# A change to a kernel

A Trainium2 kernel in raw Bass. Each change is traced through the code before it is run; then its result is given, and at the end why.

## The inputs

The reference program's inputs, by name, type and shape:

~~~text
x: float32 [32, 100, 128]
ctx_1024: float32 [32, 1444, 128]
mask_BxS_bf1: bool [32, 100]
L0_xattn_W_q: float32 [128, 128]
L0_xattn_W_k: float32 [128, 128]
L0_xattn_W_v: float32 [128, 128]
L0_xattn_W_o: float32 [128, 128]
L0_ffn_gate_w: float32 [128, 8]
L0_ffn_w1: float32 [8, 128, 512]
L0_ffn_w2: float32 [8, 512, 128]
~~~

## The kernel

This version passes the check below. Parts that the changes do not touch are left out, as marked.

~~~python
from contextlib import ExitStack
import math
import numpy as np
import concourse.bass as bass
from concourse import mybir
F32 = mybir.dt.float32
F32R = mybir.dt.float32r
U8 = mybir.dt.uint8
U32 = mybir.dt.uint32
I32 = mybir.dt.int32
ALU = mybir.AluOpType
ACT = mybir.ActivationFunctionType
AX = mybir.AxisListType
P = 128
HEADS = 16
EPS = 1e-5
CLIP = 50.0
TOP = 2
def xattn_moe(nc, x, ctx, mask, W_q, W_k, W_v, W_o, gate_w, w1, w2, out):
    B, SQ, D = x.shape
    SK = ctx.shape[1]
    E, _, F = w1.shape
    DH = D // HEADS
    TILES = -(-SK // P)
    FULL = SK // P
    TAIL = SK - FULL * P
    GROUPS = 4
    HG = HEADS // GROUPS
    GQ = HG * SQ
# ... lines 30 to 42 stand in the diff
    KEYS = [cols.stop - cols.start for cols in KEY_COLS]
    SCALE = 1.0 / math.sqrt(DH)
# ... lines 45 to 48 left out
    QB = 4
    NQ = QB * SQ
    QSTEPS = B // QB
    DVE_NORMS = 4
    FC = F // P
    CAP = B * SQ
    ROW = D + 2
    TOKEN, HOME, WEIGHT = 0, D, D + 1
    NB = 8
    YCHUNKS = 8
    YB = B // YCHUNKS
    YPOOL = YB // 4
# ... lines 61 to 90 stand in the diff
        engine.sem_inc(told, 1)
    es = ExitStack()
    with es:
        def sb(name, shape, dt=F32):
            return es.enter_context(nc.sbuf_tensor(name, shape, dt))
        def ps(name, shape):
            return es.enter_context(nc.psum_tensor(name, shape, F32))
        def sem(name):
            return es.enter_context(nc.semaphore(name))
        ident = sb("ident", [P, P])
# ... lines 101 to 105 left out
        mask_rows = sb("mask_rows", [B, SQ])
        mask_f = sb("mask_f", [SQ, B])
        w_turned = sb("w_turned", [P, 4, P])
# ... lines 109 to 112 left out
        xT = xT_and_ctx[:, 0:B * SQ]
# ... lines 114 to 116 left out
        ctxT = sb("ctxT", [P, TILES * P])
        k_full = sb("k_full", [P, KSTEPS, KC * P])
        q_full = sb("q_full", [P, SQ])
        k_hi = sb("k_hi", [P, TILES * P], F32R)
        k_lo = sb("k_lo", [P, TILES * P], F32R)
# ... lines 122 to 131 stand in the diff
        attnT = sb("attnT", [P, SQ])
# ... lines 133 to 135 left out
        rows = sb("rows", [SQ, TOP, ROW])
        zT = sb("zT", [P, SQ])
        gate_sb = sb("gate_sb", [P, E])
        logits = sb("logits", [SQ, E])
# ... lines 140 to 149 left out
        chosen = sb("chosen", [SQ, E])
        place = sb("place", [SQ, E])
# ... lines 152 to 155 left out
        base = sb("base", [SQ, E])
        before = sb("before", [SQ, SQ])
        ones = sb("ones", [SQ, SQ])
# ... lines 159 to 179 left out
        tile_in = [values[:, n * ROW:(n + 1) * ROW] for n in range(NB)]
        tile_out = [ctx_nat[1][:, n, :] for n in range(NB)]
        tile_home = [sb(f"tile_home{n}", [P, 1], U32) for n in range(NB)]
# ... lines 183 to 195 stand in the diff
        ctx_turned = sem("ctx_turned")
        ctxT_ready = sem("ctxT_ready")
        keys_projected = sem("keys_projected")
        mask_cast = sem("mask_cast")
        mask_in_psum = sem("mask_in_psum")
        mask_ready = sem("mask_ready")
        cleared = sem("cleared")
        ident_ready = sem("ident_ready")
        o_cleared = sem("o_cleared")
# ... lines 205 to 212 left out
        xT_in_psum = sem("xT_in_psum")
        xT_ready = sem("xT_ready")
        q_spread = sem("q_spread")
        q_stack_cleared = sem("q_stack_cleared")
        q_hi_ready = sem("q_hi_ready")
# ... lines 218 to 224 stand in the diff
        k_stacked = [sem(f"k_stacked{k}") for k in range(KSTEPS)]
        scores_ready = sem("scores_ready")
        exp_ready = sem("exp_ready")
        probs_ready = sem("probs_ready")
        pv_done = sem("pv_done")
# ... lines 230 to 247 left out
        place_ready = sem("place_ready")
# ... lines 249 to 265 left out
        tileT_ready = sem("tileT_ready")
# ... lines 267 to 280 left out
        dve_passed = sem("dve_passed")
# ... lines 282 to 287 stand in the diff
                engine.wait_ge(y_loaded[c], 16 * TOP)
                arithmetic.tensor_tensor(x_all[:, cols, :], x_all[:, cols, :], y_all[0][:, cols, :], ALU.add
                                         ).then_inc(first_added, 1)
                engine.wait_ge(first_added, c + 1)
# ... lines 292 to 295 left out
        def _(sp):
            def load_ctx(b, p):
                sp.dma_start(ctx_nat[p][:, 0:FULL, :],
                             ctx[b, 0:FULL * P, :].rearrange("(p t) d -> p t d", t=FULL)
                             ).then_inc(ctx_loaded[p], 16)
                sp.dma_start(ctx_nat[p][0:TAIL, FULL, :], ctx[b, FULL * P:SK, :]
                             ).then_inc(ctx_loaded[p], 16)
            for n, w in enumerate((W_q, W_k, W_v, W_o)):
                sp.dma_start(w_nat[:, n, :], w).then_inc(w_loaded, 16)
# ... lines 305 to 310 left out
            sp.dma_start(gate_sb[:], gate_w).then_inc(gate_loaded, 16)
# ... lines 312 to 316 left out
            def stack_keys(p, b):
                for k in range(KSTEPS):
                    sp.wait_ge(k_split, KSTEPS * b + k + 1)
# ... lines 320 to 397 left out
        def _(pool):
# ... lines 399 to 457 left out
            def route(f):
# ... lines 459 to 461 left out
                for k in range(TOP):
                    nc.gpsimd.indirect_dma_start(
                        out=expert_rows[0:E * CAP, :], out_offset=bass.IndirectOffsetOnAxis(ap=row_atu[:, k:k + 1], axis=0),
                        in_=rows[:, k, :], in_offset=None).then_inc(rows_sent, 16)
# ... lines 466 to 492 left out
        def _(pe):
            def turn_ctx(into, p, k):
                for j in range(KC):
                    n = P if k * KC + j < FULL else TAIL
                    last = nc.tensor.transpose(into[:, j * P:j * P + n], ctx_nat[p][0:n, k * KC + j, :],
                                               ident[0:n, 0:n])
                return last
# ... lines 500 to 510 stand in the diff
                                            w_turned[:, WV, :], start=True, stop=True)
                return last
            def turn_tokens(into, r):
                pe.wait_ge(normed_ready, QB * (r + 1))
                for j in range(QB):
# ... lines 516 to 565 stand in the diff
                last.then_inc(scores_ready, 1)
# ... lines 567 to 600 stand in the diff
            pe.wait_ge(q_stacked, QD)
            pe.wait_ge(k_stacked[0], KD)
            score_chunk(0, 0)
            def attend(i, p, b, last_one):
                for c in range(CHUNKS):
                    if c + 1 < CHUNKS:
# ... lines 607 to 613 stand in the diff
                        pe.wait_ge(q_stacked, QD * (b + 2))
# ... lines 615 to 628 stand in the diff
                                pe.wait_ge(o_cleared, 1)
# ... lines 630 to 636 stand in the diff
            with pe.Fori(1, B // 2 - 1) as i:
                attend(i, 0, 2 * i, False)
                attend(i, 1, 2 * i + 1, False)
            attend(B // 2 - 1, 0, B - 2, False)
# ... lines 641 to 658 stand in the diff
                pe.wait_ge(w1_ready, t + 1)
# ... lines 660 to 666 stand in the diff
            def down(t, n):
                expert = pe.value_load(table[0:1, 0, bass.ds(t, 1)], min_val=0, max_val=E - 1)
                pe.wait_ge(hidden_ready, t + 1)
# ... lines 670 to 676 stand in the diff
            turn_tile(0, 0, 0)
            def tile(t, n, i):
                if not (isinstance(t, int) and t == NT - 1):
# ... lines 680 to 690 left out
        @block.scalar
# ... lines 692 to 726 stand in the diff
            for step, (name, k) in enumerate(ALONE):
# ... lines 728 to 749 stand in the diff
            attend(1)
            with act.Fori(1, B // 2 - 1) as i:
                attend(2 * i)
                attend(2 * i + 1)
# ... lines 754 to 772 stand in the diff
                if not (isinstance(t, int) and t == NT - 1):
# ... lines 774 to 780 left out
            tile(NT - 1, 0)
# ... lines 782 to 820 stand in the diff
                    dve.wait_ge(x_loaded[r], 16)
                for b in range(r * QB, (r + 1) * QB):
                    ins = nc.vector.bn_stats(stats[:, b, :], x_all[:, b, :])
                ins.then_inc(stats_ready, 1)
# ... lines 825 to 827 left out
                ins.then_inc(moments_ready, 1)
            def first_norm(r):
                dve.wait_ge(rstd_ready, r + 1)
                for j in range(QB):
                    b = r * QB + j
                    nc.vector.tensor_scalar(normed[r][:, j, :], x_all[:, b, :], moments[:, b, 0:1],
                                            rstd[:, b:b + 1], ALU.subtract, ALU.mult).then_inc(normed_ready, 1)
            dve.wait_ge(mask_loaded, 16)
            nc.vector.tensor_copy(mask_rows[:], mask_u8[:]).then_inc(mask_cast, 1)
# ... lines 837 to 842 left out
            for r in range(2, QSTEPS):
# ... lines 844 to 854 stand in the diff
            nc.vector.tensor_copy(first_row[:], base_i[0:1, :]).then_inc(ids_step, 1)
            nc.vector.tensor_copy(home[:], home_i[:]).then_inc(homes_next, 1)
            nc.vector.tensor_copy(tile_no[:], tile_i[:]).then_inc(ids_step, 1)
# ... lines 858 to 871 stand in the diff
                for h in range(2):
                    dst = attn[:].rearrange("q (g s h d) -> q s h g d", g=GROUPS, s=2, h=2)[:, :, h, :, :]
                    r = rden[:].rearrange("q (s h) g -> q s h g", s=2)[:, :, h, :]
# ... lines 875 to 891 stand in the diff
                carry_wait(dve, dve_passed)
                nc.vector.bn_aggr(moments1[:], stats1[:]).then_inc(moments1_ready, 1)
            def norm_tokens(f):
# ... lines 895 to 897 left out
                for k in range(TOP):
# ... lines 899 to 908 stand in the diff
                carry_wait(dve, dve_passed)
                nc.vector.max_index(top_at[:], top8[:], logits[:]).then_inc(top_at_ready, 1)
                nc.vector.tensor_tensor(gate_diff[:], top8[:, 1:2], top8[:, 0:1], ALU.subtract
                                        ).then_inc(gate_diff_ready, 1)
            def pick(f):
# ... lines 914 to 916 left out
                nc.vector.tensor_tensor(picks[:], expert_ids[:].unsqueeze(1).broadcast_to([SQ, TOP, E]),
                                        top_atf[:].unsqueeze(2).broadcast_to([SQ, TOP, E]), ALU.is_equal
# ... lines 919 to 933 stand in the diff
                dve.wait_ge(weight_ready, f + 1)
                nc.vector.tensor_tensor(rows[:, 1, WEIGHT:WEIGHT + 1], rows[:, 0, WEIGHT:WEIGHT + 1], gate_exp[:],
                                        ALU.mult).then_inc(weights_ready, 1)
                dve.wait_ge(place_of_ready, f + 1)
# ... lines 938 to 952 stand in the diff
                        take_sums(b - 1)
                    if c >= 1:
# ... lines 955 to 968 stand in the diff
# ... lines 969 to 974 left out
# ... lines 975 to 981 stand in the diff
                    pick(B - 1)
            step = 0
            def chain(ins):
                nonlocal step
# ... lines 986 to 992 stand in the diff
            chain(nc.vector.tensor_copy(tiles_of[:], tiles_s[:]))
            nc.vector.tensor_scalar(unused[:], tiles_of[:], -1.0, float(CAP // P), ALU.mult, ALU.add
# ... lines 995 to 1021 left out
            def take_home(t, n, i):
                dve.wait_ge(tile_loaded[n], 16 * (i + 1))
                if not isinstance(t, int) or t >= NB:
                    dve.wait_ge(y_sent[n], 16 * i)
# ... lines 1026 to 1032 stand in the diff
                if not (isinstance(t, int) and t == NT - 1):
# ... lines 1034 to 1068 left out
~~~

## The check

Each version is built for the chip and then run in the instruction-level simulator with its race detector on. The run must end, and the outputs must be finite and agree with the reference within bounds. A version can fail by a data race, a semaphore race, a deadlock, NaN or inf, wrong values, a read of memory that it has not written, or a refusal by the build. The simulator fills memory that was never written with NaN and refuses most reads of bytes that still belong to an earlier tile.

## Change 1, to the kernel above

~~~diff
--- before.py
+++ after.py
@@ -30,13 +30,14 @@
     PAIRS = HEADS // 2
     VW = 2 * DH + 1
     PQ = 2 * SQ
-    CB = 3
-    CHUNKS = TILES * GROUPS // CB
-    RING = 8
-    LAST_CHUNK = [(t * GROUPS + GROUPS - 1) // CB for t in range(TILES)]
+    UNITS = [3, 2, 3, 2, 3, 2, 3, 2, 2, 2] * 2
+    CHUNKS = len(UNITS)
+    FIRST_UNIT = [sum(UNITS[:c]) for c in range(CHUNKS)]
+    RING = CHUNKS // 2
+    RING_UNITS = FIRST_UNIT[RING]
+    SB0, SB1 = 3, 2
     HALVES = 2 * TILES
-    LAG = 2
-    HALF_AT = [4 * (h // 6) + LAG + (2, 2, 2, 4, 4, 4)[h % 6] for h in range(HALVES)]
+    HALF_AT = [5, 5, 6, 6, 8, 8] + [10] * 6 + [12, 15, 15, 15, 18, 18, 20, 20] + [22] * 4
     KC = 4
     KSTEPS = TILES // KC
     KEY_COLS = [slice(k * KC * P, min((k + 1) * KC * P, SK)) for k in range(KSTEPS)]
@@ -61,30 +62,37 @@
     NOWHERE = 1 << 20
     NT = (TOP * B * SQ + E * (P - 1)) // P
     assert (NT - 1) % NB == 0 and CAP % P == 0
-    assert CHUNKS == 16 and TILES == 12 and B % 2 == 0 and D == P
+    assert sum(UNITS) == TILES * GROUPS and 2 * RING_UNITS == TILES * GROUPS
+    assert max(UNITS[0::2]) <= SB0 and max(UNITS[1::2]) <= SB1
+    assert TILES == 12 and B % 2 == 0 and D == P
     PREPARE = [("query", 0)]
     for k in range(KSTEPS):
         PREPARE += [("turn", k), ("key", k)]
     PREPARE += [("value", k) for k in range(KSTEPS)]
     FINISH = [("heads", 0), ("queries", 0), ("project", 0), ("tokens", 0), ("gate", 0), ("rank", 0)]
-    STEPS = (PREPARE[1:7] + FINISH[:3] + PREPARE[:1] + PREPARE[7:8] + FINISH[3:5] + PREPARE[8:] + FINISH[5:])
+    STEPS = [("turn", 0), ("turn", 1), ("key", 0), ("key", 1), ("heads", 0), ("query", 0), ("queries", 0),
+             ("turn", 2), ("project", 0), ("key", 2), ("value", 0), ("tokens", 0), ("gate", 0), ("value", 1),
+             ("value", 2), ("rank", 0)]
+    STEP_AT = [0, 1, 2, 4, 4, 5, 8, 8, 9, 10, 12, 12, 13, 14, 17, 19]
     IN_LAST = [s in FINISH for s in STEPS]
     ALONE = PREPARE[7:9] + [("first query", n) for n in range(2)] + PREPARE[9:]
     FIRST_STEPS = [s if s in PREPARE else ("norm", QSTEPS - len(FINISH) + FINISH.index(s)) for s in STEPS]
-    assert len(STEPS) == CHUNKS and QSTEPS - len(FINISH) == 2
-    PROJECTED, GATED = STEPS.index(("project", 0)), STEPS.index(("gate", 0))
-    def scratch_step(b, c):
-        if isinstance(b, int) and b == B - 1:
-            c = sum(IN_LAST[:c])
-        return len(STEPS) * b + len(ALONE) + c
+    assert len(STEPS) == len(STEP_AT) and len(STEPS) % 2 == 0 and QSTEPS - len(FINISH) == 2
+    PROJECTED, GATED = [STEP_AT[STEPS.index((name, 0))] for name in ("project", "gate")]
+    def scratch_step(b, n):
+        return len(STEPS) * b + len(ALONE) + n
+    def scratch_use(b, n):
+        use = len(ALONE) + n
+        return use % 2, len(STEPS) // 2 * b + use // 2
     def planned(b, c):
-        if isinstance(b, int) and b == 0:
-            return FIRST_STEPS[c]
-        if isinstance(b, int) and b == B - 1 and not IN_LAST[c]:
-            return None, 0
-        return STEPS[c]
-    def last_tile(c):
-        return (c * CB + CB - 1) // GROUPS
+        first = isinstance(b, int) and b == 0
+        last = isinstance(b, int) and b == B - 1
+        steps = [n for n in range(len(STEPS)) if STEP_AT[n] == c and (not last or IN_LAST[n])]
+        return [((FIRST_STEPS if first else STEPS)[n], sum(IN_LAST[:n]) if last else n) for n in steps]
+    def chunk_of(unit):
+        return max(c for c in range(CHUNKS) if FIRST_UNIT[c] <= unit)
+    def last_tile_under(c):
+        return (FIRST_UNIT[c] + UNITS[c] - 1 - RING_UNITS) // GROUPS
     def later(b, least=1):
         return not isinstance(b, int) or b >= least
     def carry_wait(engine, told):
@@ -122,10 +130,10 @@
         k_stack = [sb(f"k_stack{p}", [P, GROUPS, TILES * P], F32R) for p in range(2)]
         v_both = sb("v_both", [P, 2, TILES, PAIRS, VW])
         v_ones = [v_both[:, p, :, :, :] for p in range(2)]
-        probs = sb("probs", [P, RING, CB, GQ])
-        first_normed = probs[0:SQ, 0, :, :].rearrange("q m c -> q (m c)")[:, 0:2 * QB * D].rearrange(
+        probs = sb("probs", [P, RING_UNITS, GQ])
+        first_normed = probs[0:SQ, 0:3, :].rearrange("q m c -> q (m c)")[:, 0:2 * QB * D].rearrange(
             "q (n j d) -> q n j d", n=2, j=QB)
-        w_nat = probs[:, 1, :, :].rearrange("p m c -> p (m c)")[:, 0:4 * P].rearrange("p (n c) -> p n c", n=4)
+        w_nat = probs[:, 3:5, :].rearrange("p m c -> p (m c)")[:, 0:4 * P].rearrange("p (n c) -> p n c", n=4)
         o_raw = sb("o_raw", [P, GQ])
         rden = sb("rden", [SQ, 4, GROUPS])
         attn = sb("attn", [SQ, D])
@@ -183,13 +191,16 @@
         w1_tile = ctxT[:, 0:2 * F].rearrange("p (n f) -> p n f", n=2)
         tileT = ctxT[:, 2 * F:2 * F + 2 * P].rearrange("p (n r) -> p n r", n=2)
         hiddenT = k_full[:, 0:2, :].rearrange("p n (c r) -> p n c r", c=FC)
-        y_all = [probs[0:SQ].rearrange("p r m q -> p (r m q)")[:, 0:B * D].rearrange("q (b d) -> q b d", b=B),
+        y_all = [probs[0:SQ].rearrange("p u q -> p (u q)")[:, 0:B * D].rearrange("q (b d) -> q b d", b=B),
                  xT_and_ctx[0:SQ, 0:E * F].rearrange("q (b d) -> q b d", b=B)]
         expert_rows = nc.dram_tensor("expert_rows", [E * CAP + P, ROW], F32, kind="Internal").ap()
         outputs = nc.dram_tensor("expert_outputs", [TOP * B * SQ, D], F32, kind="Internal").ap()
-        scores = ps("scores", [P, 2, CB, 512])
+        scores = ps("scores", [P, SB0 + SB1, 512])
         o_sum = ps("o_sum", [P, 512])
-        scratch = ps("scratch", [P, 512])
+        scratch = ps("scratch", [P, 2, 512])
+        hidden_in = [scores[:, n, :] for n in range(2)]
+        y_in = [scores[:, 2 + n, 0:D] for n in range(2)]
+        turned_in = [scores[:, 4, 0:P], scratch[:, 0, 0:P]]
         x_loaded = [sem(f"x_loaded{h}") for h in range(2)]
         w_loaded = sem("w_loaded")
         mask_loaded = sem("mask_loaded")
@@ -218,7 +229,7 @@
         q_stacked = sem("q_stacked")
         ctx_loaded = [sem(f"ctx_loaded{p}") for p in range(2)]
         scratch_filled = sem("scratch_filled")
-        scratch_emptied = sem("scratch_emptied")
+        scratch_emptied = [sem(f"scratch_emptied{n}") for n in range(2)]
         k_hi_ready = sem("k_hi_ready")
         k_split = sem("k_split")
         q_split = sem("q_split")
@@ -282,6 +293,17 @@
         pool_passed = sem("pool_passed")
         sp_passed = sem("sp_passed")
         WQ, WK, WV, WO = range(4)
+        FIRST_KEYS_IN = (3, 4, 2)
+        def score_banks(c):
+            first = SB0 * (c % 2)
+            return scores[:, first:first + UNITS[c], 0:GQ]
+        def probs_of(c):
+            first = FIRST_UNIT[c] % RING_UNITS
+            return probs[:, first:first + UNITS[c], :]
+        def all_emptied(engine, b, n):
+            for late in range(2):
+                bank, use = scratch_use(b, n - 1 - late)
+                engine.wait_ge(scratch_emptied[bank], use + 1)
         def add_outputs(engine, arithmetic, start, stop, first_added, both_added):
             for c in range(YCHUNKS):
                 cols = slice(c * YB + start, c * YB + stop)
@@ -500,11 +522,11 @@
             def project_k(into, k):
                 return nc.tensor.matmul(into[:, 0:KEYS[k]], w_turned[:, WK, :], ctxT[:, KEY_COLS[k]],
                                         start=True, stop=True)
-            def project_q(b):
+            def project_q(scratch, b):
                 cols = slice(b * SQ, (b + 1) * SQ) if isinstance(b, int) else bass.ds(b * SQ, SQ)
                 last = nc.tensor.matmul(scratch[:, 0:SQ], w_turned[:, WQ, :], xT[:, cols], start=True, stop=True)
                 return last
-            def project_v(k):
+            def project_v(scratch, k):
                 for j in range(KC):
                     t = k * KC + j
                     last = nc.tensor.matmul(scratch[:, j * P:(j + 1) * P], ctxT[:, t * P:(t + 1) * P],
@@ -516,50 +538,52 @@
                     last = nc.tensor.transpose(into[:, j * SQ:(j + 1) * SQ], normed[r][:, j, :],
                                                ident[0:SQ, 0:SQ])
                 return last
-            def into_scratch(name, k, p, b, f, step):
-                if not (isinstance(step, int) and step == 0):
-                    pe.wait_ge(scratch_emptied, step)
+            def into_scratch(name, k, p, b, f, at):
+                bank, use = at
+                if not (isinstance(use, int) and use == 0):
+                    pe.wait_ge(scratch_emptied[bank], use)
+                into = scratch[:, bank, :]
                 if name == "norm":
-                    last = turn_tokens(scratch, k)
+                    last = turn_tokens(into, k)
                 elif name == "first query":
-                    last = project_q(k)
+                    last = project_q(into, k)
                 elif name == "query":
-                    last = project_q(B - 1 if isinstance(b, int) and b + 1 == B else b + 1)
+                    last = project_q(into, B - 1 if isinstance(b, int) and b + 1 == B else b + 1)
                 elif name == "turn":
-                    last = turn_ctx(scratch, p, k)
+                    last = turn_ctx(into, p, k)
                 elif name == "key":
-                    last = project_k(scratch, k)
+                    last = project_k(into, k)
                 elif name == "value":
-                    last = project_v(k)
+                    last = project_v(into, k)
                 elif name == "heads":
                     pe.wait_ge(o_taken, f + 1)
                     for n in range(4):
-                        last = nc.tensor.transpose(scratch[0:SQ, n * P:(n + 1) * P],
+                        last = nc.tensor.transpose(into[0:SQ, n * P:(n + 1) * P],
                                                    o_raw[:, n * SQ:(n + 1) * SQ], ident[:])
                 elif name == "queries":
-                    last = nc.tensor.transpose(scratch[:, 0:SQ], attn[:], ident[0:SQ, 0:SQ])
+                    last = nc.tensor.transpose(into[:, 0:SQ], attn[:], ident[0:SQ, 0:SQ])
                 elif name == "project":
-                    last = nc.tensor.matmul(scratch[0:SQ, 0:D], attnT[:], w_turned[:, WO, :],
+                    last = nc.tensor.matmul(into[0:SQ, 0:D], attnT[:], w_turned[:, WO, :],
                                             start=True, stop=True)
                 elif name == "tokens":
                     pe.wait_ge(rows_ready, f + 1)
-                    last = nc.tensor.transpose(scratch[:, 0:SQ], rows[:, 0, TOKEN:D], ident[0:SQ, 0:SQ])
+                    last = nc.tensor.transpose(into[:, 0:SQ], rows[:, 0, TOKEN:D], ident[0:SQ, 0:SQ])
                 elif name == "gate":
                     if isinstance(f, int) and f == 0:
                         pe.wait_ge(gate_loaded, 16)
-                    last = nc.tensor.matmul(scratch[0:SQ, 0:E], zT[:], gate_sb[:], start=True, stop=True)
+                    last = nc.tensor.matmul(into[0:SQ, 0:E], zT[:], gate_sb[:], start=True, stop=True)
                 else:
                     pe.wait_ge(chosen_ready, f + 1)
                     if isinstance(f, int) and f == 0:
                         pe.wait_ge(before_step, 2)
                         pe.wait_ge(rows_ones_ready, 1)
-                    nc.tensor.matmul(scratch[0:SQ, 0:E], before[:], chosen[:], start=True, stop=True)
-                    last = nc.tensor.matmul(scratch[0:SQ, E:2 * E], ones[:], chosen[:], start=True, stop=True)
+                    nc.tensor.matmul(into[0:SQ, 0:E], before[:], chosen[:], start=True, stop=True)
+                    last = nc.tensor.matmul(into[0:SQ, E:2 * E], ones[:], chosen[:], start=True, stop=True)
                 last.then_inc(scratch_filled, 1)
             def score_chunk(p, c):
-                for m in range(CB):
-                    t, g = divmod(c * CB + m, GROUPS)
-                    last = nc.tensor.matmul(scores[:, c % 2, m, 0:GQ],
+                for m in range(UNITS[c]):
+                    t, g = divmod(FIRST_UNIT[c] + m, GROUPS)
+                    last = nc.tensor.matmul(score_banks(c)[:, m, :],
                                             k_stack[p][:, g, t * P:(t + 1) * P],
                                             q_stack[p][:, :, g, :],
                                             start=True, stop=True)
@@ -567,34 +591,35 @@
             def weigh_values(p, h):
                 t, s = divmod(h, 2)
                 for g in range(GROUPS):
-                    c, m = divmod(t * GROUPS + g, CB)
+                    u = (t * GROUPS + g) % RING_UNITS
                     last = nc.tensor.matmul(o_sum[32 * g:32 * g + VW, s * PQ:(s + 1) * PQ],
                                             v_ones[p][:, t, 2 * g + s, :],
-                                            probs[:, c % RING, m, s * PQ:(s + 1) * PQ],
+                                            probs[:, u, s * PQ:(s + 1) * PQ],
                                             start=(t == 0 and s == 0), stop=(t == TILES - 1),
                                             skip_group_check=True)
                 last.then_inc(pv_done, 1)
             pe.wait_ge(w_loaded, 64)
             pe.wait_ge(ident_ready, 2)
             for n in range(4):
-                last = nc.tensor.transpose(scores[:, 1, 2, n * P:(n + 1) * P], w_nat[:, n, :], ident[:])
+                last = nc.tensor.transpose(scores[:, 3, n * P:(n + 1) * P], w_nat[:, n, :], ident[:])
             last.then_inc(w_in_psum, 1)
             pe.wait_ge(ctx_loaded[0], 32)
             pe.wait_ge(cleared, 3)
             for k in range(KSTEPS):
-                turn_ctx(scores[:, 0, k, :], 0, k).then_inc(ctx_turned, 1)
+                turn_ctx(scores[:, k, :], 0, k).then_inc(ctx_turned, 1)
             pe.wait_ge(w_turned_ready, 1)
             for k in range(KSTEPS):
                 pe.wait_ge(ctxT_ready, k + 1)
-                project_k(scores[:, 1, k, :], k).then_inc(keys_projected, 1)
+                project_k(scores[:, FIRST_KEYS_IN[k], :], k).then_inc(keys_projected, 1)
             pe.wait_ge(mask_cast, 1)
-            nc.tensor.transpose(scores[0:SQ, 0, 2, 0:B], mask_rows[:], ident[0:B, 0:B]).then_inc(mask_in_psum, 1)
+            pe.wait_ge(o_cleared, 1)
+            nc.tensor.transpose(scores[0:SQ, 2, 480:480 + B], mask_rows[:], ident[0:B, 0:B]).then_inc(mask_in_psum, 1)
             for step, (name, k) in enumerate(ALONE):
                 if (name, k) == ("first query", 0):
                     for r in range(2):
-                        turn_tokens(scores[:, 0, r, :], r).then_inc(xT_in_psum, 1)
+                        turn_tokens(scores[:, r, :], r).then_inc(xT_in_psum, 1)
                     pe.wait_ge(xT_ready, 1)
-                into_scratch(name, k, 0, 0, None, step)
+                into_scratch(name, k, 0, 0, None, (step % 2, step // 2))
             pe.wait_ge(xT_ready, 2)
             pe.wait_ge(k_split, KSTEPS)
             pe.wait_ge(mask_ready, 1)
@@ -607,7 +632,7 @@
                         if later(b) or c >= 1:
                             pe.wait_ge(exp_ready, CHUNKS * b + c)
                         for k in range(1, KSTEPS):
-                            if c + 1 == k * KC * GROUPS // CB:
+                            if c + 1 == chunk_of(k * KC * GROUPS):
                                 pe.wait_ge(k_stacked[k], KD * (b + 1))
                         score_chunk(p, c + 1)
                     elif not last_one:
@@ -615,14 +640,13 @@
                         pe.wait_ge(k_stacked[0], KD * (b + 2))
                         pe.wait_ge(exp_ready, CHUNKS * b + c)
                         score_chunk(1 - p, 0)
-                    name, k = planned(b, c)
-                    if name == "turn" and k == 0:
-                        pe.wait_ge(ctx_loaded[1 - p], 32 * (i + 1 + p))
-                    if name:
-                        into_scratch(name, k, 1 - p, b + 1, b - 1, scratch_step(b, c))
+                    for (name, k), n in planned(b, c):
+                        if name == "turn" and k == 0:
+                            pe.wait_ge(ctx_loaded[1 - p], 32 * (i + 1 + p))
+                        into_scratch(name, k, 1 - p, b + 1, b - 1, scratch_use(b, n))
                     for h in range(HALVES):
                         if HALF_AT[h] == c:
-                            pe.wait_ge(probs_ready, CHUNKS * b + LAST_CHUNK[h // 2] + 1)
+                            pe.wait_ge(probs_ready, CHUNKS * b + chunk_of(h // 2 * GROUPS + GROUPS - 1) + 1)
                             if h == 0 and later(b):
                                 pe.wait_ge(o_taken, b)
                             elif h == 0:
@@ -630,7 +654,7 @@
                                 pe.wait_ge(cleared, 9)
                             weigh_values(p, h)
                         elif HALF_AT[h] == c + CHUNKS and later(b):
-                            pe.wait_ge(probs_ready, CHUNKS * (b - 1) + LAST_CHUNK[h // 2] + 1)
+                            pe.wait_ge(probs_ready, CHUNKS * (b - 1) + chunk_of(h // 2 * GROUPS + GROUPS - 1) + 1)
                             weigh_values(1 - p, h)
             attend(0, 0, 0, False)
             attend(0, 1, 1, False)
@@ -641,18 +665,18 @@
             attend(B // 2 - 1, 1, B - 1, True)
             for h in range(HALVES):
                 if HALF_AT[h] >= CHUNKS:
-                    pe.wait_ge(probs_ready, CHUNKS * (B - 1) + LAST_CHUNK[h // 2] + 1)
+                    pe.wait_ge(probs_ready, CHUNKS * (B - 1) + chunk_of(h // 2 * GROUPS + GROUPS - 1) + 1)
                     weigh_values(1, h)
             for n, (name, k) in enumerate(FINISH):
-                into_scratch(name, k, None, None, B - 1, scratch_step(B - 1, CHUNKS) + n)
-            pe.wait_ge(scratch_emptied, scratch_step(B - 1, CHUNKS) + len(FINISH))
+                into_scratch(name, k, None, None, B - 1, scratch_use(B - 1, len(FINISH) + n))
+            all_emptied(pe, B - 1, 2 * len(FINISH))
             pe.wait_ge(table_ready, 2)
             pe.wait_ge(w_experts_loaded, 16 * (1 + E))
             def turn_tile(t, n, i):
                 pe.wait_ge(tile_loaded[n], 16 * (i + 1))
                 if not isinstance(t, int) or t >= 2:
                     pe.wait_ge(tileT_ready, t - 1)
-                nc.tensor.transpose(scores[:, n % 2, 2, 0:P], tile_in[n][:, TOKEN:D], ident[:]
+                nc.tensor.transpose(turned_in[n % 2], tile_in[n][:, TOKEN:D], ident[:]
                                     ).then_inc(tile_turned, 1)
             def up(t, n):
                 pe.wait_ge(tileT_ready, t + 1)
@@ -660,7 +684,7 @@
                 if not isinstance(t, int) or t >= 2:
                     pe.wait_ge(hidden_ready, t - 1)
                 for c in range(FC):
-                    last = nc.tensor.matmul(scores[:, n % 2, 0, c * P:(c + 1) * P],
+                    last = nc.tensor.matmul(hidden_in[n % 2][:, c * P:(c + 1) * P],
                                             w1_tile[:, n % 2, c * P:(c + 1) * P], tileT[:, n % 2, :],
                                             start=True, stop=True)
                 last.then_inc(hidden_in_psum, 1)
@@ -670,7 +694,7 @@
                 if not isinstance(t, int) or t >= 2:
                     pe.wait_ge(y_ready, t - 1)
                 for c in range(FC):
-                    last = nc.tensor.matmul(scores[:, n % 2, 1, 0:D], hiddenT[:, n % 2, c, :],
+                    last = nc.tensor.matmul(y_in[n % 2], hiddenT[:, n % 2, c, :],
                                             w2_sb[:, bass.ds(expert, 1), c, :].rearrange("f o d -> f (o d)"),
                                             start=(c == 0), stop=(c == FC - 1))
                 last.then_inc(y_in_psum, 1)
@@ -692,35 +716,35 @@
         def _(act):
             act.wait_ge(w_in_psum, 1)
             nc.scalar.copy(w_turned[:, WQ:WV, :].rearrange("p n (h d g) -> p n h d g", h=HG, d=DH),
-                           scores[:, 1, 2, WQ * P:WV * P].rearrange("p (n g h d) -> p n h d g", n=2, g=GROUPS, h=HG))
-            nc.scalar.copy(w_turned[:, WV:, :].rearrange("p n d -> p (n d)"), scores[:, 1, 2, WV * P:]
+                           scores[:, 3, WQ * P:WV * P].rearrange("p (n g h d) -> p n h d g", n=2, g=GROUPS, h=HG))
+            nc.scalar.copy(w_turned[:, WV:, :].rearrange("p n d -> p (n d)"), scores[:, 3, WV * P:]
                            ).then_inc(w_turned_ready, 1)
             for k in range(KSTEPS):
                 act.wait_ge(ctx_turned, k + 1)
-                nc.scalar.copy(ctxT[:, KEY_COLS[k]], scores[:, 0, k, 0:KEYS[k]]).then_inc(ctxT_ready, 1)
-            def take(name, k, b, f, step):
+                nc.scalar.copy(ctxT[:, KEY_COLS[k]], scores[:, k, 0:KEYS[k]]).then_inc(ctxT_ready, 1)
+            def take(name, k, b, f, step, bank):
                 if name not in ("norm", "turn", "key", "first query", "query", "queries", "tokens"):
                     return
                 act.wait_ge(scratch_filled, step + 1)
                 if name == "norm":
-                    nc.scalar.copy(xT[:, k * NQ:(k + 1) * NQ], scratch[:, 0:NQ]).then_inc(scratch_emptied, 1)
+                    nc.scalar.copy(xT[:, k * NQ:(k + 1) * NQ], scratch[:, bank, 0:NQ]).then_inc(scratch_emptied[bank], 1)
                 elif name == "turn":
-                    nc.scalar.copy(ctxT[:, KEY_COLS[k]], scratch[:, 0:KEYS[k]]).then_inc(scratch_emptied, 1)
+                    nc.scalar.copy(ctxT[:, KEY_COLS[k]], scratch[:, bank, 0:KEYS[k]]).then_inc(scratch_emptied[bank], 1)
                 elif name == "key":
                     if later(b):
                         act.wait_ge(k_split, KSTEPS * (b - 1) + k + 1)
-                    nc.scalar.copy(k_full[:, k, 0:KEYS[k]], scratch[:, 0:KEYS[k]]).then_inc(scratch_emptied, 1)
+                    nc.scalar.copy(k_full[:, k, 0:KEYS[k]], scratch[:, bank, 0:KEYS[k]]).then_inc(scratch_emptied[bank], 1)
                 elif name == "first query":
                     if k:
                         act.wait_ge(q_split, k)
-                    nc.scalar.copy(q_full[:], scratch[:, 0:SQ]).then_inc(scratch_emptied, 1)
+                    nc.scalar.copy(q_full[:], scratch[:, bank, 0:SQ]).then_inc(scratch_emptied[bank], 1)
                 elif name == "query":
                     act.wait_ge(q_split, b + 1)
-                    nc.scalar.copy(q_full[:], scratch[:, 0:SQ]).then_inc(scratch_emptied, 1)
+                    nc.scalar.copy(q_full[:], scratch[:, bank, 0:SQ]).then_inc(scratch_emptied[bank], 1)
                 elif name == "queries":
-                    nc.scalar.copy(attnT[:], scratch[:, 0:SQ]).then_inc(scratch_emptied, 1)
+                    nc.scalar.copy(attnT[:], scratch[:, bank, 0:SQ]).then_inc(scratch_emptied[bank], 1)
                 else:
-                    nc.scalar.copy(zT[:], scratch[:, 0:SQ]).then_inc(scratch_emptied, 1)
+                    nc.scalar.copy(zT[:], scratch[:, bank, 0:SQ]).then_inc(scratch_emptied[bank], 1)
             def second_share(f):
                 act.wait_ge(gate_diff_ready, f + 1)
                 nc.scalar.activation(gate_exp[:], gate_diff[:], ACT.Exp).then_inc(gate_exp_ready, 1)
@@ -728,22 +752,21 @@
                 if (name, k) == ("first query", 0):
                     for r in range(2):
                         act.wait_ge(xT_in_psum, r + 1)
-                        nc.scalar.copy(xT[:, r * NQ:(r + 1) * NQ], scores[:, 0, r, 0:NQ]).then_inc(xT_ready, 1)
+                        nc.scalar.copy(xT[:, r * NQ:(r + 1) * NQ], scores[:, r, 0:NQ]).then_inc(xT_ready, 1)
                 if name == "value":
                     act.wait_ge(scratch_filled, step + 1)
                     nc.scalar.copy(v_ones[0][:, k * KC:(k + 1) * KC, :, 0:2 * DH],
-                                   scratch[:].rearrange("p (t n d) -> p t n d", t=KC, n=PAIRS)
-                                   ).then_inc(scratch_emptied, 1)
-                take(name, k, 0, None, step)
+                                   scratch[:, step % 2, :].rearrange("p (t n d) -> p t n d", t=KC, n=PAIRS)
+                                   ).then_inc(scratch_emptied[step % 2], 1)
+                take(name, k, 0, None, step, step % 2)
             def attend(b):
                 for c in range(CHUNKS):
                     act.wait_ge(scores_ready, CHUNKS * b + c + 1)
                     if later(b) or c >= RING:
-                        act.wait_ge(pv_done, HALVES * b + 2 * last_tile(c - RING) + 2)
-                    nc.scalar.activation(probs[:, c % RING, :, :], scores[:, c % 2, :, 0:GQ], ACT.Exp,
-                                         scale=SCALE).then_inc(exp_ready, 1)
-                    name, k = planned(b, c)
-                    take(name, k, b + 1, b - 1, scratch_step(b, c))
+                        act.wait_ge(pv_done, HALVES * b + 2 * last_tile_under(c) + 2)
+                    nc.scalar.activation(probs_of(c), score_banks(c), ACT.Exp, scale=SCALE).then_inc(exp_ready, 1)
+                    for (name, k), n in planned(b, c):
+                        take(name, k, b + 1, b - 1, scratch_step(b, n), scratch_use(b, n)[0])
                     if c == GATED + 2 and later(b):
                         second_share(b - 1)
             attend(0)
@@ -754,19 +777,19 @@
             attend(B - 2)
             attend(B - 1)
             for n, (name, k) in enumerate(FINISH):
-                take(name, k, None, B - 1, scratch_step(B - 1, CHUNKS) + n)
+                take(name, k, None, B - 1, scratch_step(B - 1, len(FINISH) + n), scratch_use(B - 1, len(FINISH) + n)[0])
             second_share(B - 1)
             nc.scalar.activation(warm[:], gate_diff[:], ACT.Gelu_apprx_tanh)
             def take_tile(t, n):
                 act.wait_ge(tile_turned, t + 1)
                 if not isinstance(t, int) or t >= 2:
                     act.wait_ge(hidden_in_psum, t - 1)
-                nc.scalar.copy(tileT[:, n % 2, :], scores[:, n % 2, 2, 0:P]).then_inc(tileT_ready, 1)
+                nc.scalar.copy(tileT[:, n % 2, :], turned_in[n % 2]).then_inc(tileT_ready, 1)
             def gelu(t, n):
                 act.wait_ge(hidden_in_psum, t + 1)
                 if not isinstance(t, int) or t >= 2:
                     act.wait_ge(y_in_psum, t - 1)
-                nc.scalar.activation(hiddenT[:, n % 2, :, :], scores[:, n % 2, 0, :].rearrange("p (c r) -> p c r", c=FC),
+                nc.scalar.activation(hiddenT[:, n % 2, :, :], hidden_in[n % 2].rearrange("p (c r) -> p c r", c=FC),
                                      ACT.Gelu_apprx_tanh).then_inc(hidden_ready, 1)
             take_tile(0, 0)
             def tile(t, n):
@@ -782,39 +805,41 @@
         @block.vector
         def _(dve):
             nc.vector.memset(o_sum[:], 0.0).then_inc(o_cleared, 1)
-            def split_keys(b, k, step):
+            def split_keys(b, k, at):
                 cols = KEY_COLS[k]
-                dve.wait_ge(scratch_emptied, step + 1)
+                bank, use = at
+                dve.wait_ge(scratch_emptied[bank], use + 1)
                 if later(b):
                     dve.wait_ge(k_stacked[k], KD * b)
                 nc.vector.tensor_copy(k_hi[:, cols], k_full[:, k, 0:KEYS[k]]).then_inc(k_hi_ready, 1)
                 dve.wait_ge(k_hi_ready, KSTEPS * b + k + 1)
                 nc.vector.tensor_tensor(k_lo[:, cols], k_full[:, k, 0:KEYS[k]], k_hi[:, cols].bitcast(F32),
                                         ALU.subtract).then_inc(k_split, 1)
-            def split_queries(b, step):
-                dve.wait_ge(scratch_emptied, step + 1)
+            def split_queries(b, at):
+                bank, use = at
+                dve.wait_ge(scratch_emptied[bank], use + 1)
                 if later(b):
                     dve.wait_ge(q_spread, QS * b)
                 nc.vector.tensor_copy(q_parts[:, 0, :], q_full[:]).then_inc(q_hi_ready, 1)
                 dve.wait_ge(q_hi_ready, b + 1)
                 nc.vector.tensor_tensor(q_parts[:, 1, :], q_full[:], q_parts[:, 0, :].bitcast(F32), ALU.subtract
                                         ).then_inc(q_split, 1)
-            def split(name, k, b, step):
+            def split(name, k, b, at):
                 if name == "key":
-                    split_keys(b, k, step)
+                    split_keys(b, k, at)
                 if name == "query":
-                    split_queries(b + 1, step)
-            def take_values(p, k, step):
+                    split_queries(b + 1, at)
+            def take_values(p, k, step, bank):
                 dve.wait_ge(scratch_filled, step + 1)
                 nc.vector.tensor_copy(v_ones[p][:, k * KC:(k + 1) * KC, :, 0:2 * DH],
-                                      scratch[:].rearrange("p (t n d) -> p t n d", t=KC, n=PAIRS)
-                                      ).then_inc(scratch_emptied, 1)
+                                      scratch[:, bank, :].rearrange("p (t n d) -> p t n d", t=KC, n=PAIRS)
+                                      ).then_inc(scratch_emptied[bank], 1)
             def first_keys(k):
                 cols = KEY_COLS[k]
                 dve.wait_ge(keys_projected, k + 1)
-                nc.vector.tensor_copy(k_hi[:, cols], scores[:, 1, k, 0:KEYS[k]]).then_inc(k_hi_ready, 1)
+                nc.vector.tensor_copy(k_hi[:, cols], scores[:, FIRST_KEYS_IN[k], 0:KEYS[k]]).then_inc(k_hi_ready, 1)
                 dve.wait_ge(k_hi_ready, k + 1)
-                nc.vector.tensor_tensor(k_lo[:, cols], scores[:, 1, k, 0:KEYS[k]], k_hi[:, cols].bitcast(F32),
+                nc.vector.tensor_tensor(k_lo[:, cols], scores[:, FIRST_KEYS_IN[k], 0:KEYS[k]], k_hi[:, cols].bitcast(F32),
                                         ALU.subtract).then_inc(k_split, 1)
             def moments_of(r):
                 if r < 2:
@@ -844,11 +869,11 @@
                 moments_of(r)
                 if r == 3:
                     for n in range(2):
-                        split_queries(n, ALONE.index(("first query", n)))
+                        split_queries(n, divmod(ALONE.index(("first query", n)), 2)[::-1])
             for r in range(2, DVE_NORMS):
                 first_norm(r)
             dve.wait_ge(mask_in_psum, 1)
-            nc.vector.tensor_copy(mask_f[:], scores[0:SQ, 0, 2, 0:B]).then_inc(mask_ready, 1)
+            nc.vector.tensor_copy(mask_f[:], o_sum[0:SQ, 448:448 + B]).then_inc(mask_ready, 1)
             dve.wait_ge(ids_step, 4)
             nc.vector.tensor_copy(expert_ids[:], expert_ids_i[:]).then_inc(ids_step, 1)
             nc.vector.tensor_copy(base[:], base_i[:]).then_inc(ids_step, 1)
@@ -858,14 +883,15 @@
             dve.wait_ge(ids_step, 8)
             def clip(b, c):
                 dve.wait_ge(exp_ready, CHUNKS * b + c + 1)
-                chunk = probs[:, c % RING, :, :].rearrange("p m q -> p (m q)")
+                chunk = probs_of(c).rearrange("p u q -> p (u q)")
                 nc.vector.tensor_scalar(chunk, chunk, LOW, HIGH, ALU.max, ALU.min).then_inc(probs_ready, 1)
             def take_sums(b):
                 dve.wait_ge(pv_done, HALVES * (b + 1))
                 nc.vector.tensor_copy(o_raw[:], o_sum[:, 0:GQ]).then_inc(o_taken, 1)
-            def heads(f, step):
+            def heads(f, step, at):
+                bank, use = at
                 dve.wait_ge(scratch_filled, step + 1)
-                sums = scratch[0:SQ, :].rearrange("q (s h g w) -> q s h g w", s=2, h=2, g=GROUPS)
+                sums = scratch[0:SQ, bank, :].rearrange("q (s h g w) -> q s h g w", s=2, h=2, g=GROUPS)
                 nc.vector.reciprocal(rden[:].rearrange("q (s h) g -> q s h g", s=2),
                                      sums[:, :, :, :, 2 * DH]).then_inc(rden_ready, 1)
                 dve.wait_ge(rden_ready, f + 1)
@@ -875,17 +901,18 @@
                     ins = nc.vector.tensor_tensor(
                         dst, sums[:, :, h, :, h * DH:(h + 1) * DH],
                         r.unsqueeze(3).broadcast_to([SQ, 2, GROUPS, DH]), ALU.mult)
-                ins.then_inc(scratch_emptied, 1)
+                ins.then_inc(scratch_emptied[bank], 1)
             def tokens_of(f):
                 return x_all[:, bass.ds(f, 1), :].rearrange("q o d -> q (o d)")
-            def project(f, step):
+            def project(f, step, at):
+                bank, use = at
                 dve.wait_ge(scratch_filled, step + 1)
                 if isinstance(f, int) and f == 0:
                     dve.wait_ge(mask_ready, 1)
-                nc.vector.scalar_tensor_tensor(out=tokens_of(f), in0=scratch[0:SQ, 0:D],
+                nc.vector.scalar_tensor_tensor(out=tokens_of(f), in0=scratch[0:SQ, bank, 0:D],
                                                scalar=mask_f[:, bass.ds(f, 1)], in1=tokens_of(f),
-                                               op0=ALU.mult, op1=ALU.add).then_inc(scratch_emptied, 1)
-                dve.wait_ge(scratch_emptied, step + 1)
+                                               op0=ALU.mult, op1=ALU.add).then_inc(scratch_emptied[bank], 1)
+                dve.wait_ge(scratch_emptied[bank], use + 1)
                 carry_wait(dve, dve_passed)
                 nc.vector.bn_stats(stats1[:], tokens_of(f)).then_inc(stats1_ready, 1)
                 dve.wait_ge(stats1_ready, f + 1)
@@ -899,10 +926,11 @@
                     ins = nc.vector.tensor_scalar(rows[:, k, TOKEN:D], tokens_of(f), moments1[:, 0:1],
                                                   rstd1[:, 1:2], ALU.subtract, ALU.mult)
                 ins.then_inc(rows_ready, 1)
-            def best_two(f, step):
+            def best_two(f, step, at):
+                bank, use = at
                 dve.wait_ge(scratch_filled, step + 1)
-                nc.vector.tensor_copy(logits[:], scratch[0:SQ, 0:E]).then_inc(scratch_emptied, 1)
-                dve.wait_ge(scratch_emptied, step + 1)
+                nc.vector.tensor_copy(logits[:], scratch[0:SQ, bank, 0:E]).then_inc(scratch_emptied[bank], 1)
+                dve.wait_ge(scratch_emptied[bank], use + 1)
                 carry_wait(dve, dve_passed)
                 nc.vector.max(top8[:], logits[:]).then_inc(top_ready, 1)
                 dve.wait_ge(top_ready, f + 1)
@@ -919,15 +947,16 @@
                                         ).then_inc(picks_ready, 1)
                 dve.wait_ge(picks_ready, f + 1)
                 nc.vector.tensor_tensor(chosen[:], picks[:, 0, :], picks[:, 1, :], ALU.add).then_inc(chosen_ready, 1)
-            def rank(f, step):
+            def rank(f, step, at):
+                bank, use = at
                 dve.wait_ge(gate_exp_ready, f + 1)
                 nc.vector.tensor_scalar(gate_sum[:], gate_exp[:], 1.0, None, ALU.add).then_inc(gate_sum_ready, 1)
                 dve.wait_ge(scratch_filled, step + 1)
-                nc.vector.tensor_tensor(place[:], scratch[0:SQ, 0:E], base[:], ALU.add).then_inc(place_ready, 1)
+                nc.vector.tensor_tensor(place[:], scratch[0:SQ, bank, 0:E], base[:], ALU.add).then_inc(place_ready, 1)
                 dve.wait_ge(gate_sum_ready, f + 1)
                 nc.vector.reciprocal(rows[:, 0, WEIGHT:WEIGHT + 1], gate_sum[:]).then_inc(weight_ready, 1)
-                nc.vector.tensor_tensor(base[:], scratch[0:SQ, E:2 * E], base[:], ALU.add
-                                        ).then_inc(scratch_emptied, 1)
+                nc.vector.tensor_tensor(base[:], scratch[0:SQ, bank, E:2 * E], base[:], ALU.add
+                                        ).then_inc(scratch_emptied[bank], 1)
                 dve.wait_ge(place_ready, f + 1)
                 nc.vector.tensor_tensor(place_of[:], picks[:], place[:].unsqueeze(1).broadcast_to([SQ, TOP, E]),
                                         ALU.mult).then_inc(place_of_ready, 1)
@@ -938,15 +967,15 @@
                 nc.vector.tensor_reduce(row_at[:], place_of[:], AX.X, ALU.add).then_inc(row_at_ready, 1)
                 dve.wait_ge(row_at_ready, f + 1)
                 nc.vector.tensor_copy(row_atu[:], row_at[:]).then_inc(routes_ready, 1)
-            def finish(name, f, step):
+            def finish(name, f, step, at):
                 if name == "heads":
-                    heads(f, step)
+                    heads(f, step, at)
                 if name == "project":
-                    project(f, step)
+                    project(f, step, at)
                 if name == "gate":
-                    best_two(f, step)
+                    best_two(f, step, at)
                 if name == "rank":
-                    rank(f, step)
+                    rank(f, step, at)
             def attend(p, b):
                 for c in range(CHUNKS):
                     if c == HALF_AT[-1] + 1 - CHUNKS and later(b):
@@ -955,14 +984,13 @@
                         clip(b, c - 1)
                     elif later(b):
                         clip(b - 1, CHUNKS - 1)
-                    name, k = planned(b, c)
                     if later(b) and c == PROJECTED + 2:
                         norm_tokens(b - 1)
-                    if name == "value":
-                        take_values(1 - p, k, scratch_step(b, c))
-                    if c:
-                        split(*planned(b, c - 1), b + 1, scratch_step(b, c - 1))
-                    finish(name, b - 1, scratch_step(b, c))
+                    for (name, k), n in planned(b, c):
+                        if name == "value":
+                            take_values(1 - p, k, scratch_step(b, n), scratch_use(b, n)[0])
+                        split(name, k, b + 1, scratch_use(b, n))
+                        finish(name, b - 1, scratch_step(b, n), scratch_use(b, n))
                     if later(b) and c == GATED + 1:
                         pick(b - 1)
             attend(0, 0)
@@ -975,7 +1003,7 @@
             clip(B - 1, CHUNKS - 1)
             take_sums(B - 1)
             for n, (name, k) in enumerate(FINISH):
-                finish(name, B - 1, scratch_step(B - 1, CHUNKS) + n)
+                finish(name, B - 1, scratch_step(B - 1, len(FINISH) + n), scratch_use(B - 1, len(FINISH) + n))
                 if name == "project":
                     norm_tokens(B - 1)
                 if name == "gate":
@@ -986,7 +1014,7 @@
                 step += 1
                 ins.then_inc(table_step, 1)
                 dve.wait_ge(table_step, step)
-            dve.wait_ge(scratch_emptied, scratch_step(B - 1, CHUNKS) + len(FINISH))
+            all_emptied(dve, B - 1, 2 * len(FINISH))
             chain(nc.vector.scalar_tensor_tensor(out=tiles_i[:], in0=base[0:1, :], scalar=float(P - 1),
                                                  in1=first_row[:], op0=ALU.add, op1=ALU.subtract))
             chain(nc.vector.tensor_scalar(tiles_s[:], tiles_i[:], int(math.log2(P)), None, ALU.arith_shift_right))
@@ -1026,7 +1054,7 @@
                 nc.vector.tensor_copy(tile_home[n][:], tile_in[n][:, HOME:HOME + 1]).then_inc(home_ready, 1)
             def weigh(t, n):
                 dve.wait_ge(y_in_psum, t + 1)
-                nc.vector.tensor_scalar(tile_out[n], scores[:, n % 2, 1, 0:D], tile_in[n][:, WEIGHT:WEIGHT + 1],
+                nc.vector.tensor_scalar(tile_out[n], y_in[n % 2], tile_in[n][:, WEIGHT:WEIGHT + 1],
                                         None, ALU.mult).then_inc(y_ready, 1)
             place_w1(0, 0)
             def tile(t, n, i):
~~~

### Trace

1. The hunks in order.
 - Constants: `CB`, `LAST_CHUNK` and `LAG` go; `UNITS`, `FIRST_UNIT`, `RING_UNITS` and `STEP_AT` arrive; `RING` and `HALF_AT` change. `scratch_step` splits into a step number and `scratch_use` (bank, use).
 - SBUF: `probs` becomes `[P, RING_UNITS, GQ]`, with views `first_normed`, `w_nat` and `y_all[0]`.
 - PSUM: `scores` becomes 5 banks, `scratch` 2, `o_sum` stays 1. Expert-phase views `hidden_in`, `y_in`, `turned_in`.
 - Semaphores: `scratch_emptied` becomes two. Helpers `score_banks`, `probs_of`, `all_emptied`.
 - PE: scratch bank parameter, new unit indices, startup banks, mask transpose moved, new wait on `o_cleared`.
 - ACT: bank parameter, new ring wait, new views.
 - DVE: bank parameter, startup banks, mask read moved, `split` moved to its own chunk, expert views.

2. Sizes. `UNITS` sums to (3+2+3+2+3+2+3+2+2+2)*2 = 48 = 12*4, and the first ten entries sum to 24, so `RING` = 10 and `RING_UNITS` = 24. Even entries are at most 3, odd ones exactly 2. Old `probs` had 8*3 = 24 units, so its size is unchanged. PSUM was 6+1+1 banks and is now 5+1+2 = 8. No chunk crosses unit 24. Space closes.

3. Scratch parity. `PREPARE[7:9]` is values 0 and 1, so `ALONE` is value 0, value 1, first query 0, first query 1, value 2: five steps. Step 0 of batch 0 is use 5, bank 1, use index 2; earlier bank-1 uses are steps 1 and 3, two of them. Each batch adds 16 steps, 8 per bank. In the last batch n counts 0..5 and `FINISH` continues at 6..11; `all_emptied(…, 12)` takes n = 11 and 10, one per bank. `split_queries` uses `divmod(2,2)[::-1]` = (0,1) and `divmod(3,2)[::-1]` = (1,1), matching PE. This closes on `return use % 2, len(STEPS) // 2 * b + use // 2`.

4. Ring reuse. ACT waits `HALVES * b + 2 * last_tile_under(c) + 2`. For c = 10, FIRST_UNIT = 24, so units 0..2 lie under tile 0 and the wait is 2 halves. PE does halves 0 and 1 at chunk 5. For c = 0 of a later batch, (0+3-1-24)//4 = -6, giving 24b-10, so 14 halves of the previous batch, covering tiles 0..6. The overwritten units 24..26 belong to tile 6, closed. PE has done halves through `HALF_AT` 15 by chunk 15, which is 16 of them, before c = 0 of the next batch. For c = 19, units 46..47 lie over units 22..23, tile 5, so 12 halves; the six entries of 10 make 12 at chunk 10. Closed.

5. Late halves. `HALF_AT` = 22 means chunk 2 of the next batch; DVE takes sums at c = 3, and PE reaches half 0 at chunk 5 after `pe.wait_ge(o_taken, b)`. "heads" runs at chunk 4 after `o_taken` f+1. DVE at c = 3 has issued `take_sums` before its c = 4 heads. No cycle is visible. Probabilities for tile 11 come from chunk 19, which DVE clips at the next batch's c = 0, before PE needs them at c = 2.

6. Startup PSUM. Weights are turned into bank 3; context turns use banks 0, 1, 2; projected keys use `FIRST_KEYS_IN = (3, 4, 2)`. Keys 0 reuse bank 3 after `pe.wait_ge(w_turned_ready, 1)`. Keys 2 reuse bank 2 after `pe.wait_ge(ctxT_ready, k + 1)` with k = 2, so ACT has emptied it. Tokens then use banks 0 and 1, whose context copies are covered by the same waits. Closed.

7. Mask. The write is `nc.tensor.transpose(scores[0:SQ, 2, 480:480 + B], mask_rows[:], ident[0:B, 0:B]).then_inc(mask_in_psum, 1)`. The read is `nc.vector.tensor_copy(mask_f[:], o_sum[0:SQ, 448:448 + B])`. Who writes `o_sum` columns 448.. before that read? Only `nc.vector.memset(o_sum[:], 0.0)`: `weigh_values` runs after `mask_ready`. So `mask_f` is all zero, finite. `project` then multiplies the attention output by zero, which drops the attention from every token. The memset is ordered before the read through `o_cleared`, PE and `mask_in_psum`, so this read is no race.

8. The same write in bank 2. Does anything else use bank 2 at that time? `first_keys(2)` on DVE reads `scores[:, FIRST_KEYS_IN[k], 0:KEYS[k]]` = bank 2, all 128 partitions, twice. PE issues the transpose after `project_k(2)`, waiting only for `mask_cast` and `o_cleared`. `mask_cast` comes from the DVE copy of `mask_u8`. The printed DVE text has no call of `first_keys` before that copy; its calls stand in lines left out after it. Thus `mask_cast` does not say that the key reads are over. `o_cleared` is the first DVE instruction and does not either. `k_split` at `KSTEPS` is awaited by PE only later, before `score_chunk`.

9. Bytes against banks. `KEYS[2]` depends on SK; the columns may be disjoint from 480. The Trainium skill's PSUM page states that TensorE writes and VectorE reads of one bank and quadrant collide whichever columns they touch, and asks for semaphores by bank. Partitions 0:SQ lie inside the reader's 128. DVE is released by `keys_projected` = 3 just as PE goes on to the transpose, so nothing keeps them apart. In the older code the mask went to bank (0,2), already drained through `ctxT_ready`; that protection is lost.

10. Remaining places. `hidden_in` banks 0, 1, `y_in` 2, 3, `turned_in` bank 4 and scratch bank 0 are distinct. Scratch bank 0 is free after `all_emptied`. DVE `split` for key now waits `scratch_emptied` in the same chunk; of the splits, ACT's copy there needs only earlier ones. Closed.

11. Weighing. Two faults come from the one line: a transpose into bank 2 unordered against the DVE key reads, and a mask read from a bank holding zeros. The first is met at startup and is expected from the detector as a PSUM bank conflict; were it judged by bytes alone, the zero mask would give wrong values at the end. The forecast is a data race, with wrong values as the close alternative.

Verdict before the run: it fails with a data race (chance of passing: 3 in 100).

### Result

The version failed with a data race.

~~~text
PsumBankConflict: PSUM bank conflict (core 0): DVE READ(scores) and the earlier PE WRITE(scores) both use PSUM bank 2, partitions 0-31, and nothing orders them: the earlier instruction is PE instruction #20 and engine DVE is only synchronized with PE instructions through #19.
Prior Instruction I-1082 :  PE Matmult wait:S[o_cleared]>=1 out=[dt.float32@scores_set+1504:[[2560, 100], [1, 32]]] in=[dt.float32@ident_set:[[128, 32], [1, 32]], dt.float32@mask_rows_set:[[100, 32], [1, 100]]] start_tensor_calc=True stop_tensor_calc=True is_transpose=True tile_size=(32, 128) tile_position=(0, 0)  update:S[mask_in_psum]++1
Current Instruction I-4571 : DVE TensorCopy wait:S[keys_projected]>=3 out=[dt.float32r@k_hi_set+1024:[[1536, 128], [1, 420]]] in=[dt.float32@scores_set+1024:[[2560, 128], [1, 420]]]  update:S[k_hi_ready]++1
~~~

## Trying a fix

Steps 7 and 8 found it: PE instruction #20 writes the mask to bank 2 while DVE reads `first_keys(2)`. The write belongs in `o_sum` columns 448:480. The split of `scratch_emptied` likewise loses order where `queries`, `project` or `gate` consumes the other bank's copy.

~~~diff
--- before.py
+++ after.py
@@ -544,4 +544,6 @@
                     pe.wait_ge(scratch_emptied[bank], use)
                 into = scratch[:, bank, :]
+                if name in ("queries", "project", "gate"):
+                    pe.wait_ge(scratch_emptied[1 - bank], use + bank)
                 if name == "norm":
                     last = turn_tokens(into, k)
@@ -614,5 +616,5 @@
             pe.wait_ge(mask_cast, 1)
             pe.wait_ge(o_cleared, 1)
-            nc.tensor.transpose(scores[0:SQ, 2, 480:480 + B], mask_rows[:], ident[0:B, 0:B]).then_inc(mask_in_psum, 1)
+            nc.tensor.transpose(o_sum[0:SQ, 448:448 + B], mask_rows[:], ident[0:B, 0:B]).then_inc(mask_in_psum, 1)
             for step, (name, k) in enumerate(ALONE):
                 if (name, k) == ("first query", 0):
~~~

`o_cleared` orders the memset before the transpose; `mask_ready` keeps `weigh_values` after the mask read. Columns 448:480 lie past GQ = 400. Bank 0 at use u has u earlier bank-1 uses; bank 1 has u + 1 in bank 0, giving `use + bank`. This orders `attn`, `attnT` and `zT`; their producers run in earlier chunks, so no cycle appears. Left-out Pool and SP waits tied to the step order remain the main risk. Chance of passing: 77 in 100.

The patched version passed the check.

The run confirms that the version with both hunks passes; it was not run on a chip. Moving the mask write cures the bank conflict and leaves the new layout whole. The `scratch_emptied` wait was not tested alone, so the run does not prove it necessary. Before the last batch it adds more order than needed for `queries` and `project`: there `queries` shares a bank with `heads`, and `project` shares a bank with `queries`. The try's words that the producers run in earlier chunks do not fit the `FINISH` steps after the last batch, which have no chunks; there each producer is an earlier step, so the wait closes no cycle either.

## Why change 1 failed

The rule is order by bank and quadrant, not by bytes. It comes from the message and the Trainium skill's PSUM page. Before the change the mask went to `scores[0:SQ, 0, 2, 0:B]`, apart from the keys in `scores[:, 1, k, :]`, and `ctxT_ready` had drained it.

A chip would be harmed if the accesses overlap: that page measures a TensorE write against a VectorE read of one bank and quadrant as `PSUM_COLLISION`, with wrong data (this kernel not run there).

The trace in hindsight. Steps 8 and 9 decided it, by the bank sharing and the missing wait. One detail of step 5 is false: tile 11 is units 44 to 47, of which 44 and 45 come from chunk 18 and only 46 and 47 from chunk 19. Its conclusion stands, since chunk 18 is clipped earlier.

Step 8 rested partly on left-out calls of `first_keys`; the message settles that nothing orders them. Step 9's doubt over `KEYS[2]` is settled: 420 columns, disjoint from 480.

Step 7's zero `mask_f` was masked by the earlier stop and never seen in a run; the patched version lacks that fault.

Missed after step 3: counts per bank no longer order a step behind its predecessor in the other bank. `gate` is step 12 and `tokens` step 11, and in the last batch `queries` follows `heads` in the other bank, as `project` follows `queries`. By the printed code this is a likely race on `zT`, `attn` or `attnT`. The patched version orders all three; no run showed the race itself.

To carry over. When a change relocates a PSUM operand, check that writer and reader name the same bank and columns, and that every other engine's access to that bank and quadrant is ordered with the new write, even where the columns are disjoint. When it splits one semaphore by bank, check each dependence that crosses banks.
